# Prologue rework: Pool makes the repeated halves of the fp16 q/k split, key gates come from unnormalised k, and later norm statistics share block 0's rsqrt

A Trainium2 kernel in raw Bass, reviewed for correctness before it was run.

## The reference

~~~python
import numpy as np
import jax
import jax.numpy as jnp
def _softmax(x, axis=-1):
    return jax.nn.softmax(x, axis=axis)
def _gelu(x):
    return jax.nn.gelu(x, approximate=True)
def _silu(x):
    return jax.nn.silu(x)
def _sigmoid(x):
    return jax.nn.sigmoid(x)
def _layernorm(x, axis=-1, eps=1e-05):
    m = jnp.mean(x, axis=axis, keepdims=True)
    v = jnp.var(x, axis=axis, keepdims=True)
    return (x - m) / jnp.sqrt(v + eps)
def _scatter_add(tgt, idx, src, axis=0):
    return tgt.at[idx].add(src)
def _segment_sum(src, seg, n):
    return jax.ops.segment_sum(src, seg, n)
kernel_name = 'mk_sandwich_d1_jaxref_r8_2fe901'
def setup_inputs(seed: int=0):
    np.random.seed(seed)
    _w = jnp.asarray
    def _L0_attn_setup():
        import jax, jax.numpy as jnp
        import numpy as np
        DIM = 128
        HEADS = 16
        HEAD_DIM = DIM // HEADS
        THRESH = 0.29514
        SHARP = 15.0
        LN_EPS = 1e-05
        NORM_EPS = 1e-12
        def _l2norm(t):
            n = jnp.sqrt(jnp.sum(t * t, axis=-1, keepdims=True))
            return t / jnp.maximum(n, NORM_EPS)
        key = jax.random.key(seed)
        ks = jax.random.split(key, 8)
        s = 1.0 / np.sqrt(DIM)
        sg = 1.0 / np.sqrt(HEAD_DIM)
        return {'x': jax.random.normal(ks[0], (2, 256, DIM), dtype=jnp.float32), 'Wq': jax.random.uniform(ks[1], (DIM, DIM), jnp.float32, -s, s), 'Wk': jax.random.uniform(ks[2], (DIM, DIM), jnp.float32, -s, s), 'Wv': jax.random.uniform(ks[3], (DIM, DIM), jnp.float32, -s, s), 'gq': jax.random.uniform(ks[4], (HEAD_DIM,), jnp.float32, -sg, sg), 'gk': jax.random.uniform(ks[5], (HEAD_DIM,), jnp.float32, -sg, sg), 'Wo': jax.random.uniform(ks[6], (DIM, DIM), jnp.float32, -s, s), 'bo': jax.random.uniform(ks[7], (DIM,), jnp.float32, -s, s), 'ln_w': jnp.ones((DIM,), jnp.float32), 'ln_b': jnp.zeros((DIM,), jnp.float32)}
    _L0_attn_in = _L0_attn_setup()
    def _L0_ffn_setup():
        import jax, jax.numpy as jnp
        import numpy as np
        B, S, D, F, E, K = (4, 256, 128, 512, 8, 2)
        FS = 128
        LN_EPS = 1e-05
        def _swiglu(x, gu_w, dn_w):
            gate, up = jnp.split(x @ gu_w, 2, axis=-1)
            gate = jnp.clip(gate, -10.0, 10.0)
            return jax.nn.silu(gate) * up @ dn_w
        key = jax.random.key(seed)
        ks = jax.random.split(key, 6)
        s = 0.02
        return {'x': jax.random.normal(ks[0], (B, S, D), jnp.float32), 'ln_gamma': jnp.ones((D,), jnp.float32), 'ln_beta': jnp.zeros((D,), jnp.float32), 'router_w': jax.random.normal(ks[1], (D, E), jnp.float32) * s, 'gate_up_w': jax.random.normal(ks[2], (E, D, 2 * F), jnp.float32) * s, 'down_w': jax.random.normal(ks[3], (E, F, D), jnp.float32) * s, 'shared_gate_up_w': jax.random.normal(ks[4], (D, 2 * FS), jnp.float32) * s, 'shared_down_w': jax.random.normal(ks[5], (FS, D), jnp.float32) * s}
    _L0_ffn_in = _L0_ffn_setup()
    _d = {'L0_attn_x': _L0_attn_in['x'], 'L0_attn_Wq': _L0_attn_in['Wq'], 'L0_attn_Wk': _L0_attn_in['Wk'], 'L0_attn_Wv': _L0_attn_in['Wv'], 'L0_attn_gq': _L0_attn_in['gq'], 'L0_attn_gk': _L0_attn_in['gk'], 'L0_attn_Wo': _L0_attn_in['Wo'], 'L0_attn_bo': _L0_attn_in['bo'], 'L0_attn_ln_w': _L0_attn_in['ln_w'], 'L0_attn_ln_b': _L0_attn_in['ln_b'], 'L0_ffn_ln_gamma': _L0_ffn_in['ln_gamma'], 'L0_ffn_ln_beta': _L0_ffn_in['ln_beta'], 'L0_ffn_router_w': _L0_ffn_in['router_w'], 'L0_ffn_gate_up_w': _L0_ffn_in['gate_up_w'], 'L0_ffn_down_w': _L0_ffn_in['down_w'], 'L0_ffn_shared_gate_up_w': _L0_ffn_in['shared_gate_up_w'], 'L0_ffn_shared_down_w': _L0_ffn_in['shared_down_w']}
    _x0 = _d['L0_attn_x']
    _d['L0_attn_x'] = jax.random.normal(jax.random.fold_in(jax.random.key(seed), 1), (1, 2048, 128), dtype=_x0.dtype)
    del _x0
    return _d
def reference(L0_attn_x, L0_attn_Wq, L0_attn_Wk, L0_attn_Wv, L0_attn_gq, L0_attn_gk, L0_attn_Wo, L0_attn_bo, L0_attn_ln_w, L0_attn_ln_b, L0_ffn_ln_gamma, L0_ffn_ln_beta, L0_ffn_router_w, L0_ffn_gate_up_w, L0_ffn_down_w, L0_ffn_shared_gate_up_w, L0_ffn_shared_down_w):
    def _L0_attn_ref(x, Wq, Wk, Wv, gq, gk, Wo, bo, ln_w, ln_b):
        import jax, jax.numpy as jnp
        import numpy as np
        DIM = 128
        HEADS = 16
        HEAD_DIM = DIM // HEADS
        THRESH = 0.29514
        SHARP = 15.0
        LN_EPS = 1e-05
        NORM_EPS = 1e-12
        def _l2norm(t):
            n = jnp.sqrt(jnp.sum(t * t, axis=-1, keepdims=True))
            return t / jnp.maximum(n, NORM_EPS)
        B, T, D = x.shape
        mu = jnp.mean(x, axis=-1, keepdims=True)
        var = jnp.mean((x - mu) ** 2, axis=-1, keepdims=True)
        x_norm = (x - mu) / jnp.sqrt(var + LN_EPS) * ln_w + ln_b
        def split_heads(t):
            return t.reshape(B, T, HEADS, HEAD_DIM).transpose(0, 2, 1, 3)
        q = _l2norm(split_heads(x_norm @ Wq))
        k = _l2norm(split_heads(x_norm @ Wk))
        v = split_heads(x @ Wv)
        align = jnp.einsum('bhtd,bhsd->bhts', q, k)
        resonance = jax.nn.sigmoid((align - THRESH) * SHARP)
        gate_q = jnp.einsum('bhtd,d->bht', q, gq)
        gate_k = jnp.einsum('bhsd,d->bhs', k, gk)
        modulation = resonance * gate_q[..., :, None] * gate_k[..., None, :]
        collapse = jnp.einsum('bhts,bhsd->bhtd', modulation, v)
        collapse = collapse.transpose(0, 2, 1, 3).reshape(B, T, D)
        return collapse @ Wo + bo
    def _L0_ffn_ref(x, ln_gamma, ln_beta, router_w, gate_up_w, down_w, shared_gate_up_w, shared_down_w):
        import jax, jax.numpy as jnp
        import numpy as np
        B, S, D, F, E, K = (4, 256, 128, 512, 8, 2)
        FS = 128
        LN_EPS = 1e-05
        def _swiglu(x, gu_w, dn_w):
            gate, up = jnp.split(x @ gu_w, 2, axis=-1)
            gate = jnp.clip(gate, -10.0, 10.0)
            return jax.nn.silu(gate) * up @ dn_w
        b, s, d = x.shape
        xf = x.reshape(-1, d)
        mu = jnp.mean(xf, axis=-1, keepdims=True)
        var = jnp.var(xf, axis=-1, keepdims=True)
        xn = (xf - mu) * jax.lax.rsqrt(var + LN_EPS) * ln_gamma + ln_beta
        logits = xn @ router_w
        probs = jax.nn.softmax(logits, axis=-1)
        topv, topi = jax.lax.top_k(probs, K)
        topv = topv / jnp.sum(topv, axis=-1, keepdims=True)
        comb = jnp.sum(jax.nn.one_hot(topi, E, dtype=xn.dtype) * topv[..., None], axis=1)
        out = jnp.zeros_like(xf)
        for e in range(E):
            out = out + comb[:, e:e + 1] * _swiglu(xn, gate_up_w[e], down_w[e])
        out = out + _swiglu(xn, shared_gate_up_w, shared_down_w)
        return out.reshape(b, s, d)
    x = L0_attn_x
    x = x + _layernorm(_L0_attn_ref(_layernorm(x, axis=-1), L0_attn_Wq, L0_attn_Wk, L0_attn_Wv, L0_attn_gq, L0_attn_gk, L0_attn_Wo, L0_attn_bo, L0_attn_ln_w, L0_attn_ln_b), axis=-1)
    x = x + _layernorm(_L0_ffn_ref(_layernorm(x, axis=-1), L0_ffn_ln_gamma, L0_ffn_ln_beta, L0_ffn_router_w, L0_ffn_gate_up_w, L0_ffn_down_w, L0_ffn_shared_gate_up_w, L0_ffn_shared_down_w), axis=-1)
    return x
_drawn_inputs = setup_inputs
def setup_inputs(seed=0):
    import zlib
    import numpy as np
    out = dict(_drawn_inputs(seed))
    spreads = {'L0_attn_ln_w': (1.0, 0.2),
     'L0_attn_ln_b': (0.0, 0.1),
     'L0_ffn_ln_gamma': (1.0, 0.2),
     'L0_ffn_ln_beta': (0.0, 0.1)}
    factors = {}
    for name, (base, spread) in spreads.items():
        noise = np.random.default_rng([zlib.crc32(name.encode()), seed]).standard_normal(out[name].shape)
        drawn = base * np.exp(spread * noise) if base else spread * noise
        out[name] = jnp.asarray(drawn.astype(out[name].dtype))
    for name, factor in factors.items():
        out[name] = (out[name] * factor).astype(out[name].dtype)
    return out
~~~

## The kernel before

This version passed the check below.

Parts that the change does not touch are left out, as marked.

~~~python
from contextlib import ExitStack
import concourse.bass as bass
from concourse import mybir
P = 128
T = 2048
D = 128
H = 16
HD = D // H
SLOTS = 4
G = 4
NG = H // G
TB = 512
SUB = TB // P
NB = T // TB
ST = T // P
E = 8
F = 512
FC = F // P
NCH = E * FC + 1
GU = E * 2 * F + 2 * P
ROUNDS = NG * ST
LAG = 3
RING = LAG + 1
DEEP = 16
THRESH, SHARP, EPS, NORM_EPS = 0.29514, 15.0, 1e-5, 1e-12
QK_SCALE = 64.0
RSQRT_MAGIC = 1597463007.0
F32 = mybir.dt.float32
F32R = mybir.dt.float32r
F16 = mybir.dt.float16
BF16 = mybir.dt.bfloat16
I32 = mybir.dt.int32
U32 = mybir.dt.uint32
ALU = mybir.AluOpType
ACT = mybir.ActivationFunctionType
AX_X = mybir.AxisListType.X
C_ID, C_MA, C_MB, C_IO = 0, P, 2 * P, 3 * P
V_LNW, V_LNB, V_GAM, V_BET, V_GQ, V_GK, V_BO = 0, 1, 2, 3, 4, 5, 5 + HD
NCONST, NVEC = 3 * P + E, 5 + HD + D
BLK_STEPS = 93
TURN_ROUND, ROUTE_ROUND, FIRST_UNIT, LAST_UNIT, FINISH_ROUND = 8, 9, 10, 57, 61
PROJECT_ROUND = 62
PROLOGUE = [("project", 0), ("square", 0), ("project", 1), ("high", 0),
            ("square", 1), ("turn", 0), ("high", 1), ("project", 2), ("rounds", 2),
            ("square", 2), ("turn", 1), ("rounds", 1), ("high", 2), ("project", 3), ("rounds", 2),
            ("square", 3), ("turn", 2), ("rounds", 1), ("high", 3), ("rounds", 2), ("turn", 3)]
COMB_CHUNK = 1
def unit_round(c, part):
    return FIRST_UNIT + (3 * c + part) * (LAST_UNIT + 1 - FIRST_UNIT) // (3 * NCH)
def added_after(c):
    return c // FC if c % FC == FC - 1 or c == NCH - 1 else None
def build(nc, x, wqkv, vecs, consts, ident16, wo, router, gu, down, out):
    ctx = ExitStack()
    with ctx:
        def sb(name, shape, dt=F32):
            return ctx.enter_context(nc.sbuf_tensor(name, shape, dt))
        def sem(name):
            return ctx.enter_context(nc.semaphore(name))
        x_sb = sb("x_sb", [P, ST, D])
        const_sb = sb("const_sb", [P, NCONST])
        vec_sb = sb("vec_sb", [P, NVEC])
        id16 = sb("id16", [P, P], F16)
        w_qkv = sb("w_qkv", [P, 3 * D])
# ... lines 64 to 74 left out
        down_sb = sb("down_sb", [P, NCH, D])
        vg = sb("vg", [P, ST, H, HD])
        qT = sb("qT", [P, NG, TB], F16)
        coll = sb("coll", [P, NG, TB])
        gate_q = sb("gate_q", [P, TB])
        gq_parts = sb("gq_parts", [P, 8])
        gq16 = sb("gq16", [P, 3], BF16)
        gm_a = sb("gm_a", [P, P], BF16)
        gm_b = sb("gm_b", [P, P], BF16)
        gm_t = sb("gm_t", [P, P])
        sig_bias = sb("sig_bias", [P, 1])
        tok = sb("tok", [P, SUB, D])
        xn_hi = sb("xn_hi", [P, TB], F32R)
        xn_lo = sb("xn_lo", [P, TB], F32R)
        comb_all = sb("comb_all", [P, 2, TB])
        bst = sb("bst", [P, ST - SUB, 6])
        mv = sb("mv", [P, ST, 2])
        small = sb("small", [P, 3, SUB])
        var12 = sb("var12", [P, 2, ST])
        fac12 = sb("fac12", [P, 2, ST])
        fac_t = sb("fac_t", [P, 2, ST])
        fac2 = sb("fac2", [P, ST])
        logit = sb("logit", [P, SUB, E])
        top = sb("top", [P, SUB, 8])
        topi = sb("topi", [P, SUB, 8], U32)
        topf = sb("topf", [P, SUB, 2])
        pause = sb("pause", [P, 1])
        tdiff = sb("tdiff", [P, SUB])
        twt = sb("twt", [P, 2, SUB])
        hot = sb("hot", [P, 3, SUB, E])
        work = sb("work", [P, 12 * TB])
        gate_c = [work[:, n * TB:(n + 1) * TB] for n in (0, 1)]
        prod = [work[:, n * TB:(n + 1) * TB] for n in (2, 3)]
# ... lines 108 to 111 left out
        tmp = work[:, 10 * TB:11 * TB]
        xnT = work[:, 11 * TB:12 * TB]
        result = xnT.rearrange("p (s d) -> p s d", s=SUB)
        combT = tmp[0:E, :]
        hT = work[:, 0:TB]
        raw = [m.rearrange("p (s n) -> p s n", s=SUB)
               for m in (work[:, TB:4 * TB], coll[:, 0:3, :].rearrange("p g t -> p (g t)"))]
        q_out = comb_all[:].rearrange("p n t -> p (n t)").bitcast(F16).rearrange("p (g t) -> p g t", g=NG)
        qk = work[:, 4 * TB:6 * TB].rearrange("p (w n) -> p w n", w=2)
        sq = work[:, 6 * TB:8 * TB].rearrange("p (n d) -> p n d", d=HD)
        split = work[:, 8 * TB:12 * TB].bitcast(F16).rearrange(
            "p (w n s d) -> p w n s d", w=2, s=SLOTS, d=HD)
        ssq = sb("ssq", [P, 2, SUB * H])
        rn = sb("rn", [P, 2 * SUB * H])
        rn_t = sb("rn_t", [P, 2 * SUB * H])
        gk_s = sb("gk_s", [P, SUB * H])
        q_dram = nc.dram_tensor("q_dram", (NB, P, NG, TB), F16).ap()
        comb_dram = nc.dram_tensor("comb_dram", (E, TB), F32).ap()
        with (nc.sbuf_tensor("kT", [P, NG, T], F16) as kT, nc.sbuf_tensor("q_pad", [P, NG, G, TB], F16) as q_pad,
              nc.sbuf_tensor("res", [P, 2, G, TB], F32) as res):
            pass
        late_gu = sb("late_gu", [P, DEEP, 2, 2, P], F32R)
        late_down = sb("late_down", [P, DEEP, 2, P], F32R)
        S = ctx.enter_context(nc.psum_tensor("S", [P, G, TB], F32))
        AV = ctx.enter_context(nc.psum_tensor("AV", [P, TB], F32))
        GB = ctx.enter_context(nc.psum_tensor("GB", [P, TB], F32))
        UB = ctx.enter_context(nc.psum_tensor("UB", [P, TB], F32))
        OB = ctx.enter_context(nc.psum_tensor("OB", [P, TB], F32))
        ident = const_sb[:, C_ID:C_ID + P]
        iota = const_sb[:, C_IO:C_IO + E]
        def col(n):
            return vec_sb[:, n:n + 1]
        in_x = sem("in_x")
        in_xs = sem("in_xs")
        in_w = sem("in_w")
        in_down = sem("in_down")
# ... lines 148 to 150 left out
        bias_mm = sem("bias_mm")
        pro = sem("pro")
        h_ready = sem("h_ready")
        hT_mm = sem("hT_mm")
        hT_ready = sem("hT_ready")
        qkv_mm = sem("qkv_mm")
        raw_ready = sem("raw_ready")
        qk_ready = sem("qk_ready")
        sq_ready = sem("sq_ready")
        unit_ready = sem("unit_ready")
        hi_ready = sem("hi_ready")
        lo_ready = sem("lo_ready")
        vg_ready = sem("vg_ready")
        qk_tr = sem("qk_tr")
        qk_copied = sem("qk_copied")
        q_saved = sem("q_saved")
        q0_staged = sem("q0_staged")
        act_warm = sem("act_warm")
        q_staged = [sem(f"q_staged{g}") for g in range(NG)]
        gu_high = sem("gu_high")
        gu_split = sem("gu_split")
        down_high = sem("down_high")
        down_split = sem("down_split")
        score_mm = sem("score_mm")
        sig_done = sem("sig_done")
# ... lines 176 to 227 left out
        def comb_bank(i):
            return S[:, 3, :] if late(i) else GB[:]
        def rsqrt(link, v, y, t):
            link(nc.vector.tensor_scalar(t.bitcast(I32), v.bitcast(I32), 1, None, ALU.logical_shift_right))
            link(nc.vector.tensor_scalar(y.bitcast(I32), t.bitcast(I32), -1.0, RSQRT_MAGIC, ALU.mult, ALU.add))
# ... lines 233 to 236 left out
        class Steps:
            def __init__(self, eng, s, base):
                self.eng, self.s, self.base, self.n = eng, s, base, 0
            def count(self, ins):
                self.n += 1
                ins.then_inc(self.s, 1)
            def after(self, n):
                self.eng.wait_ge(self.s, self.base + n)
            def __call__(self, ins, alone=False):
                self.count(ins)
                self.eng.wait_ge(self.s, self.base + self.n)
                if alone:
                    self.eng.memset(pause[:], 0.0)
        def wait(eng, s, value):
            if not isinstance(value, int) or value > 0:
                eng.wait_ge(s, value)
        block = ctx.enter_context(nc.Block())
        @block.sync
        def _(sp):
            sp.dma_start(x_sb[:, 0:SUB, :], x[:, 0:SUB, :]).then_inc(in_x, 16)
            for dst, src in ((w_qkv, wqkv), (wo_sb, wo), (rw_sb, router)):
                sp.dma_start(dst[:], src).then_inc(in_w, 16)
            sp.dma_start(x_sb[:, SUB:ST, :], x[:, SUB:ST, :]).then_inc(in_xs, 16)
            sp.dma_start(gu_sb[:], gu).then_inc(in_gu, 16)
            sp.dma_start(down_sb[:], down).then_inc(in_down, 16)
# ... lines 262 to 266 left out
            for b in range(NB):
                sp.wait_ge(qk_copied, 4 * b + 2)
                sp.dma_start(q_dram[b], q_out if b else qT[:]).then_inc(q_saved, 16)
            def stage(i, g, nxt):
                sp.wait_ge(gateb_mm, i * NG + g + 1)
                if isinstance(nxt, int):
                    src = q_dram[nxt]
                else:
                    src = q_dram[bass.ds(nxt, 1)].rearrange("o p g t -> (o p) g t")
                for j in range(G):
                    r = slice(32 * j, 32 * j + 32)
                    sp.dma_start(q_pad[r, g, j, :], src[r, g, :]).then_inc(q_staged[g], 16)
                sp.dma_start(qT[:, g, :], src[:, g, :]).then_inc(q_staged[g], 16)
            def experts(i, attention):
                nxt = sp.snap((i + 1) % NB) if attention else None
                sp.wait_ge(combT_ready, i)
                sp.dma_start(comb_dram, combT).then_inc(comb_saved, 16)
                sp.wait_ge(comb_saved, i * 16)
                staged = 0
                for e in range(E):
                    while attention and e >= 2 and (staged + 1) * ST < unit_round(FC * (e - 1) - 1 + LAG, 1):
                        stage(i, staged, nxt)
                        staged += 1
                    if e >= 2:
                        sp.wait_ge(acc_ready, (i - 1) * (E + 1) + e - 1)
                    sp.dma_start(comb_all[:, e % 2, :], comb_dram[e, :].partition_broadcast(P)).then_inc(comb_in[e % 2], 16)
                for g in range(staged, NG if attention else 0):
                    stage(i, g, nxt)
                sp.wait_ge(out_ready, i)
                sp.dma_start(out[:, bass.ds((i - 1) * SUB, SUB), :], result).then_inc(out_saved, 16)
            sp.wait_ge(q_saved, 16 * NB)
            for g in range(NG):
                stage(0, g, 1)
            with sp.Fori(1, NB) as i:
                experts(i, True)
            experts(NB, False)
            sp.wait_ge(out_saved, 16 * (NB + 1))
            for g in range(NG):
                sp.wait_ge(q_staged[g], NB * 5 * 16)
        @block.gpsimd
        def _(pool):
            nc.gpsimd.memset(q_pad[:].rearrange("p g j t -> p (g j t)").bitcast(F32), 0.0).then_inc(zeroed, 1)
            pool.wait_ge(in_gu, 16)
            pool.wait_ge(in_down, 16)
            def split_gate_up(i, c):
                hi, lo = split_gu(i, c)
                w = gate_up_of(c)
                if not late(i):
                    nc.gpsimd.tensor_scalar(hi, w, 1.0, 0.0, ALU.mult, ALU.add).then_inc(gu_high, 1)
                pool.wait_ge(gu_high, (i - 1) * NCH + c + 1)
                nc.gpsimd.tensor_tensor(lo, w, hi.bitcast(F32), ALU.subtract).then_inc(gu_split, 1)
            def split_down(i, c):
                hi, lo = split_dn(i, c)
                w = down_sb[:, c, :]
                if not late(i):
                    nc.gpsimd.tensor_scalar(hi, w, 1.0, 0.0, ALU.mult, ALU.add).then_inc(down_high, 1)
                pool.wait_ge(down_high, (i - 1) * NCH + c + 1)
                nc.gpsimd.tensor_tensor(lo, w, hi.bitcast(F32), ALU.subtract).then_inc(down_split, 1)
            def experts(i):
                gu_ahead, down_ahead = (DEEP - 1, DEEP - RING - 1) if late(i) else (2, 0)
                for c in range(gu_ahead):
                    split_gate_up(i, c)
                for c in range(down_ahead):
                    split_down(i, c)
                for c in range(NCH):
                    n = (i - 1) * NCH + c
                    pool.wait_ge(prod_ready, n + 1)
                    pool.wait_ge(sg_ready, n + 1)
                    if c >= 2:
                        pool.wait_ge(hid_split, n - 1)
                    if c >= RING:
                        pool.wait_ge(down_mm, n - RING + 1)
                    nc.gpsimd.tensor_tensor(hid[c % 2], prod[c % 2], sg[c % 2], ALU.mult).then_inc(hid_ready, 1)
                    if c + gu_ahead < NCH:
                        split_gate_up(i, c + gu_ahead)
                    if c + down_ahead < NCH:
                        split_down(i, c + down_ahead)
            with pool.Fori(1, NB) as i:
                experts(i)
            pool.wait_ge(av_mm, NB * ROUNDS)
            for g in range(NG):
                pool.wait_ge(q_staged[g], NB * 5 * 16)
            experts(NB)
        @block.scalar
        def _(act):
            for dst, src in ((const_sb, consts), (vec_sb, vecs), (id16, ident16)):
                act.dma_start(dst[:], src).then_inc(in_w, 16)
            act.wait_ge(setup, 1)
            nc.scalar.activation(twt[:, 0, 0:1], sig_bias[:], ACT.Sigmoid).then_inc(act_warm, 1)
            def project(b):
                act.wait_ge(hT_mm, b + 1)
                nc.scalar.activation(hT, UB[:], ACT.Copy).then_inc(hT_ready, 1)
                if b >= 2:
                    act.wait_ge(vg_ready, b - 1)
                for j in range(SUB):
                    act.wait_ge(qkv_mm, b * SUB + j + 1)
                    nc.scalar.activation(raw[b % 2][:, j, :], (GB, OB)[j % 2][:, 0:3 * D], ACT.Copy).then_inc(raw_ready, 1)
            def square(b):
                act.wait_ge(qk_ready, b * SUB + SUB)
                nc.scalar.activation(sq, qk.rearrange("p w n -> p (w n)").rearrange("p (n d) -> p n d", d=HD),
                                     ACT.Square).then_inc(sq_ready, 1)
            def high_parts(b):
                act.wait_ge(unit_ready, b + 1)
                for w, slots in ((0, (0, 2)), (1, (0, 1))):
                    for s in slots:
                        nc.scalar.activation(split[:, w, :, s, :], qk[:, w, :].rearrange("p (n d) -> p n d", d=HD),
                                             ACT.Copy).then_inc(hi_ready, 1)
            def turn(b):
                for n in range(4):
                    dst = (q_out if b else qT[:]) if n < 2 else kT[:, :, b * TB:(b + 1) * TB]
                    g = 2 * (n % 2)
                    if n == 0 and b >= 2:
                        act.wait_ge(q_saved, b * 16)
                    act.wait_ge(qk_tr, b * 4 + n + 1)
                    nc.scalar.activation(dst[:, g:g + 2, :], (UB, OB)[n % 2][:].bitcast(F16).rearrange("p (g t) -> p g t", g=2),
                                         ACT.Copy).then_inc(qk_copied, 1)
            def silu(i, c):
                n = (i - 1) * NCH + c
                act.wait_ge(gate_clipped, n + 1)
# ... lines 386 to 388 left out
            def hidden_high(i, c):
                n = (i - 1) * NCH + c
                act.wait_ge(hid_ready, n + 1)
                if c >= LAG:
                    act.wait_ge(down_mm, n - LAG + 1)
                nc.scalar.activation(hid_hi[:, c % LAG], hid[c % 2], ACT.Copy).then_inc(hid_high, 1)
            def high_gate_up(i, c):
                nc.scalar.activation(split_gu(i, c)[0], gate_up_of(c), ACT.Copy).then_inc(gu_high, 1)
            def high_down(i, c):
                nc.scalar.activation(split_dn(i, c)[0], down_sb[:, c, :], ACT.Copy).then_inc(down_high, 1)
            def top_weights(i):
                act.wait_ge(diff_ready, i)
                nc.scalar.activation(twt[:, 0, :], tdiff[:], ACT.Sigmoid, scale=-1.0).then_inc(twt_ready, 1)
                nc.scalar.activation(twt[:, 1, :], tdiff[:], ACT.Sigmoid).then_inc(twt_ready, 1)
            def sigmoids(i, k):
                for half in (0, 1):
                    act.wait_ge(score_mm, i * 2 * ROUNDS + 2 * k + half + 1)
                    if half == 0:
                        wait(act, av_mm, i * ROUNDS + k - 1)
                    nc.scalar.activation(
                        res[:, k % 2, 2 * half:2 * half + 2, :].rearrange("p h t -> p (h t)"),
                        S[:, 2 * half:2 * half + 2, :].rearrange("p h t -> p (h t)"), ACT.Sigmoid,
                        bias=-SHARP * THRESH, scale=SHARP / (QK_SCALE * QK_SCALE)).then_inc(sig_done, 1)
            def rounds(i, experts, first=0):
                for k in range(first, ROUNDS):
# ... lines 414 to 451 left out
        def _(pe):
# ... lines 453 to 455 left out
            def project_qkv(b):
                pe.wait_ge(h_ready, b * SUB + SUB)
                wait(pe, qk_copied, 4 * (b - 1))
                for j in range(SUB):
                    mm = nc.tensor.transpose(UB[:, j * P:(j + 1) * P], tok[:, j, :], ident)
                mm.then_inc(hT_mm, 1)
                pe.wait_ge(hT_ready, b + 1)
                if b == 0:
                    pe.wait_ge(setup, 5)
                for j in range(SUB):
                    if j >= 2:
                        pe.wait_ge(raw_ready, b * SUB + j - 1)
                    nc.tensor.matmul((GB, OB)[j % 2][:, 0:3 * D], hT[:, j * P:(j + 1) * P], w_qkv[:],
                                     start=True, stop=True).then_inc(qkv_mm, 1)
            def turn_qk(b, projected):
                pe.wait_ge(raw_ready, projected * SUB)
                pe.wait_ge(hi_ready, b * 4 + 4)
                for n in range(4):
                    pe.wait_ge(lo_ready, b * 2 + n // 2 + 1)
                    if n >= 2:
                        pe.wait_ge(qk_copied, b * 4 + n - 1)
                    bank = (UB, OB)[n % 2][:].bitcast(F16)
                    for gg in (0, 1):
                        for j in range(SUB):
                            first = j * H + (2 * (n % 2) + gg) * G
                            mm = nc.tensor.transpose(
                                bank[:, gg * TB + j * P:gg * TB + (j + 1) * P],
                                split[:, n // 2, first:first + G, :, :].rearrange("p n s d -> p (n s d)"), id16[:])
                    mm.then_inc(qk_tr, 1)
            def scores(i, k):
                g, s = k // ST, k % ST
                if isinstance(i, int) and i == 0:
                    pe.wait_ge(qk_copied, 4 * (s // SUB + 1))
# ... lines 489 to 491 left out
                for j in range(G):
                    if j % 2 == 0:
                        wait(pe, sig_done, i * 2 * ROUNDS + 2 * k + j // 2 - 1)
                    mm = nc.tensor.matmul(S[:, j, :], kT[:, g, s * P:(s + 1) * P], q_pad[:, g, j, :], start=True, stop=True)
                    if j % 2 == 1:
                        mm.then_inc(score_mm, 1)
            def values(i, k):
                g, s = k // ST, k % ST
                if s == 0:
                    wait(pe, coll_ready, i * NG + g)
                if isinstance(i, int) and i == 0:
                    pe.wait_ge(vg_ready, s // SUB + 1)
                for j in range(G):
                    if j % 2 == 0:
                        pe.wait_ge(sig_done, i * 2 * ROUNDS + 2 * k + j // 2 + 1)
                    mm = nc.tensor.matmul(AV[32 * j:32 * j + HD, :], vg[:, s, G * g + j, :], res[:, k % 2, j, :],
                                          start=s == 0, stop=s == ST - 1)
                mm.then_inc(av_mm, 1)
            def gate_rows(i, g, before):
# ... lines 511 to 548 left out
            def gate_up(i, c, part, gate_reader):
# ... lines 550 to 564 left out
                else:
                    pe.wait_ge(prod_ready, n - 1 if late(i) else n)
                three_passes(up_bank(i, c), hi[:, 1], lo[:, 1], xn_hi[:], xn_lo[:]).then_inc(up_mm, 1)
                if c == COMB_CHUNK:
# ... lines 569 to 571 left out
            def hidden_out(i, c):
# ... lines 573 to 575 left out
                if c % FC == 0 and c > 0:
                    pe.wait_ge(acc_ready, (i - 1) * (E + 1) + (e - 1 if late(i) else e))
                hi, lo = split_dn(i, c)
                three_passes(out_bank(i, e), hi, lo, hid_hi[:, c % LAG], hid_lo[:, c % LAG],
                             c % FC == 0, added_after(c) is not None).then_inc(down_mm, 1)
            def turn_out(i):
                pe.wait_ge(acc_ready, i * (E + 1))
# ... lines 583 to 613 left out
            for what, b in PROLOGUE:
# ... lines 615 to 619 left out
                elif what == "rounds":
                    for k in range(done, done + b):
                        scores(0, k)
                        if k > 0:
                            values(0, k - 1)
                    done += b
            rounds(0, False, done)
            with pe.Fori(1, NB) as i:
                rounds(i, True)
# ... lines 629 to 639 left out
        def _(dve):
# ... lines 641 to 644 left out
            s_var, s_t, s_fac = (small[:, n, :] for n in range(3))
            def stats(link, src, first=0, count=SUB):
                for j in range(count):
                    ins = v.bn_stats(bst[:, j, :], src(j))
                    if j < count - 1:
                        link.count(ins)
                    else:
                        link(ins, alone=True)
                aggregate(link, first, count)
            def aggregate(link, first=0, count=SUB):
                for j in range(count):
                    ins = v.bn_aggr(mv[:, first + j, :], bst[:, j, :])
                    if j < count - 1:
                        link.count(ins)
                    else:
                        link(ins)
            def variance(link, out, j0, j1, second):
                e = (1.0 + EPS, EPS * EPS) if second else (1.0, EPS)
                link(v.tensor_scalar(out, mv[:, j0:j1, 1], *e, ALU.mult, ALU.add))
            link = Steps(dve, pro, 0)
            def norms(j0, j1):
                stats(link, lambda j: x_sb[:, j0 + j, :], j0, j1 - j0)
                for n in (0, 1):
                    variance(link, var12[:, n, j0:j1], j0, j1, n)
                rsqrt(link, var12[:, :, j0:j1], fac12[:, :, j0:j1], fac_t[:, :, j0:j1])
                link(v.tensor_tensor(fac2[:, j0:j1], fac12[:, 0, j0:j1], var12[:, 0, j0:j1], ALU.mult))
                link(v.tensor_tensor(fac2[:, j0:j1], fac2[:, j0:j1], fac12[:, 1, j0:j1], ALU.mult))
            def tokens(b):
                wait(dve, hT_mm, b)
                for j in range(b * SUB, (b + 1) * SUB):
                    v.tensor_scalar(tok[:, j % SUB, :], x_sb[:, j, :], mv[:, j, 0:1], fac12[:, 0, j:j + 1],
                                    ALU.subtract, ALU.mult).then_inc(h_ready, 1)
            def set_up():
                dve.wait_ge(in_w, 6 * 16)
                v.tensor_copy(lnb_all[:], col(V_LNB).to_broadcast([P, P])).then_inc(setup, 1)
                dve.wait_ge(bias_mm, 1)
                v.tensor_copy(b_qk[:], GB[:, 0:2 * D]).then_inc(setup, 1)
                v.tensor_scalar(w_qkv[:, 0:2 * D], w_qkv[:, 0:2 * D], col(V_LNW), None, ALU.mult).then_inc(setup, 1)
            def gate_weights():
                v.tensor_copy(gq16[:, 0:1], col(V_GQ)).then_inc(setup, 1)
                dve.wait_ge(setup, 6)
                link(v.tensor_tensor(gq_parts[:, 0:1], col(V_GQ), gq16[:, 0:1], ALU.subtract))
                link(v.tensor_copy(gq16[:, 1:2], gq_parts[:, 0:1]))
                link(v.tensor_tensor(gq_parts[:, 1:2], gq_parts[:, 0:1], gq16[:, 1:2], ALU.subtract))
                link(v.tensor_copy(gq16[:, 2:3], gq_parts[:, 1:2]))
                link(v.tensor_copy(gq_parts[:, 2:5], gq16[:, 0:3]))
                link(v.tensor_scalar(gm_t[:], const_sb[:, C_MA:C_MA + P], gq_parts[:, 2:3], None, ALU.mult))
                v.scalar_tensor_tensor(out=gm_a[:], in0=const_sb[:, C_MB:C_MB + P], scalar=gq_parts[:, 3:4], in1=gm_t[:],
                                       op0=ALU.mult, op1=ALU.add).then_inc(setup, 1)
                v.tensor_scalar(gm_b[:], const_sb[:, C_MA:C_MA + P], gq_parts[:, 4:5], None, ALU.mult).then_inc(setup, 1)
            unit_k = qk[:, 1, :].rearrange("p (n d) -> p n d", d=HD)
            unit_q = qk[:, 0, :].rearrange("p (n d) -> p n d", d=HD)
            def unit(b):
                wait(dve, hi_ready, b * 4)
                for j in range(SUB):
                    dve.wait_ge(raw_ready, b * SUB + j + 1)
                    v.scalar_tensor_tensor(
                        out=qk[:, :, j * D:(j + 1) * D], in0=raw[b % 2][:, j, 0:2 * D].rearrange("p (w n) -> p w n", w=2),
                        scalar=fac2[:, b * SUB + j:b * SUB + j + 1], in1=b_qk[:].rearrange("p (w n) -> p w n", w=2),
                        op0=ALU.mult, op1=ALU.add).then_inc(qk_ready, 1)
                dve.wait_ge(qk_ready, b * SUB + SUB)
                dve.wait_ge(sq_ready, b + 1)
                ss = ssq[:].rearrange("p w n -> p (w n)")
                link(v.tensor_reduce(ss, sq, AX_X, ALU.add))
                link(v.tensor_scalar(ss, ss, NORM_EPS * NORM_EPS, None, ALU.max))
                rsqrt(link, ss, rn[:], rn_t[:])
                link(v.tensor_scalar(rn[:], rn[:], QK_SCALE, None, ALU.mult))
                both = qk.rearrange("p w n -> p (w n)").rearrange("p (n d) -> p n d", d=HD)
                v.tensor_tensor(both, both, rn[:].unsqueeze(2).to_broadcast([P, 2 * SUB * H, HD]), ALU.mult).then_inc(unit_ready, 1)
                dve.wait_ge(unit_ready, b + 1)
            def gated_values(b):
                gk = vec_sb[:, V_GK:V_GK + HD].unsqueeze(1).to_broadcast([P, SUB * H, HD])
                link(v.tensor_tensor(sq[:, 0:SUB * H, :], unit_k, gk, ALU.mult))
                link(v.tensor_reduce(gk_s[:], sq[:, 0:SUB * H, :], AX_X, ALU.add))
                link(v.tensor_scalar(gk_s[:], gk_s[:], 1.0 / QK_SCALE, None, ALU.mult))
                v.tensor_tensor(vg[:, b * SUB:(b + 1) * SUB, :, :],
                                raw[b % 2][:, :, 2 * D:3 * D].rearrange("p s (h d) -> p s h d", d=HD),
                                gk_s[:].rearrange("p (s h) -> p s h", s=SUB).unsqueeze(3).to_broadcast([P, SUB, H, HD]),
                                ALU.mult).then_inc(vg_ready, 1)
            def low_parts(b):
                dve.wait_ge(hi_ready, b * 4 + 4)
                for w, of, los in ((0, unit_q, (1, 3)), (1, unit_k, (2, 3))):
                    link(v.tensor_tensor(split[:, w, :, los[0], :], of, split[:, w, :, 0, :], ALU.subtract))
                    v.tensor_copy(split[:, w, :, los[1], :], split[:, w, :, los[0], :]).then_inc(lo_ready, 1)
            dve.wait_ge(in_x, 16)
            norms(0, SUB)
            tokens(0)
            set_up()
            dve.wait_ge(in_xs, 16)
            norms(SUB, ST)
            tokens(1)
            for b in range(NB):
                unit(b)
                if b + 2 < NB:
                    tokens(b + 2)
                gated_values(b)
                low_parts(b)
            gate_weights()
            def collapse(i, g):
                dve.wait_ge(av_mm, i * ROUNDS + (g + 1) * ST)
                dve.wait_ge(gateb_copied, i * NG + g + 1)
                if g == 0:
                    wait(dve, proj_mm, i)
                v.tensor_tensor(coll[:, g, :], AV[:], gate_q[:], ALU.mult).then_inc(coll_ready, 1)
            def attention_out(i, link):
                dve.wait_ge(proj_mm, i)
                sums = []
                for j in range(SUB + 1):
                    if j < SUB:
                        link.count(v.tensor_tensor(tok[:, j, :], OB[:, j * D:(j + 1) * D], vec_sb[:, V_BO:V_BO + D], ALU.add))
                        sums.append(link.n)
                    if j > 0:
                        link.after(sums[j - 1])
                        link.count(v.bn_stats(bst[:, j - 1, :], tok[:, j - 1, :]))
                link.after(link.n)
                dve.memset(pause[:], 0.0)
                aggregate(link)
                variance(link, s_var, 0, SUB, False)
                rsqrt(link, s_var, s_fac, s_t)
                for j in range(SUB):
                    ins = v.tensor_scalar(tok[:, j, :], tok[:, j, :], mv[:, j, 0:1], s_fac[:, j:j + 1], ALU.subtract, ALU.mult)
                    if j < SUB - 1:
                        link.count(ins)
                    else:
                        link(ins)
                link(v.tensor_tensor(x1, tok[:], x_sb[:, bass.ds((i - 1) * SUB, SUB), :], ALU.add))
                stats(link, lambda j: x1[:, j, :])
                variance(link, s_var, 0, SUB, True)
                rsqrt(link, s_var, s_fac, s_t)
                for j in range(SUB):
                    ins = v.tensor_scalar(tok[:, j, :], x1[:, j, :], mv[:, j, 0:1], s_fac[:, j:j + 1], ALU.subtract, ALU.mult)
                    if j < SUB - 1:
                        link.count(ins)
                    else:
                        ins.then_inc(n2_ready, 1)
            def expert_in(i):
                dve.wait_ge(n2_mm, i)
                dve.wait_ge(out_saved, i * 16)
                v.tensor_scalar(xnT, UB[:], col(V_GAM), col(V_BET), ALU.mult, ALU.add).then_inc(xn_ready, 1)
                dve.wait_ge(xn_ready, i * 3 - 2)
                v.tensor_copy(xn_hi[:], xnT).then_inc(xn_ready, 1)
                dve.wait_ge(xn_ready, i * 3 - 1)
                v.tensor_tensor(xn_lo[:], xnT, xn_hi[:].bitcast(F32), ALU.subtract).then_inc(xn_ready, 1)
            def choose(i, link):
                dve.wait_ge(router_mm, i)
                link(v.tensor_copy(logit[:], GB[:, 0:SUB * E].rearrange("p (s e) -> p s e", s=SUB)), alone=True)
                for j in range(SUB):
# ... lines 792 to 794 left out
                    else:
                        link(ins)
                v.tensor_tensor(tdiff[:], top[:, :, 1], top[:, :, 0], ALU.subtract).then_inc(diff_ready, 1)
                for j in range(SUB):
                    ins = v.max_index(topi[:, j, :], top[:, j, :], logit[:, j, :])
# ... lines 800 to 807 left out
            def combine(i, link):
                dve.wait_ge(twt_ready, i * 2)
                for n in (0, 1):
                    link(v.tensor_tensor(hot[:, n], hot[:, n], twt[:, n, :].unsqueeze(2).to_broadcast([P, SUB, E]), ALU.mult))
                v.tensor_tensor(hot[:, 2], hot[:, 0], hot[:, 1], ALU.add).then_inc(comb_ready, 1)
            def keep_comb(i):
                dve.wait_ge(combT_mm, i)
# ... lines 815 to 828 left out
            def hidden_low(i, c):
                dve.wait_ge(hid_high, (i - 1) * NCH + c + 1)
                v.tensor_tensor(hid_lo[:, c % LAG], hid[c % 2], hid_hi[:, c % LAG].bitcast(F32), ALU.subtract).then_inc(hid_split, 1)
            def drain(i, n, link):
                c = NCH - LAG + n
# ... lines 834 to 849 left out
            def add_expert(i, e, link):
# ... lines 851 to 856 left out
                elif e < E:
                    link(v.tensor_tensor(tmp, out_bank(i, e), comb_all[:, e % 2, :], ALU.mult))
                    dve.wait_ge(acc_ready, n + e)
                    v.tensor_tensor(acc, acc, tmp, ALU.add).then_inc(acc_ready, 1)
                else:
                    dve.wait_ge(acc_ready, n + e)
                    v.tensor_tensor(acc, acc, out_bank(i, e), ALU.add).then_inc(acc_ready, 1)
            def finish(i, link):
                dve.wait_ge(fin_mm, i)
# ... lines 866 to 868 left out
                for j in range(SUB):
                    v.tensor_scalar(tok[:, j, :], UB[:, j * P:(j + 1) * P], mv[:, j, 0:1], s_fac[:, j:j + 1],
                                    ALU.subtract, ALU.mult).then_inc(fin_read, 1)
                dve.wait_ge(fin_read, i * SUB)
                v.tensor_tensor(result, tok[:], x1, ALU.add).then_inc(out_ready, 1)
            def gates(i, g):
                dve.wait_ge(gateb_mm, i * NG + g + 1)
                wait(dve, coll_ready, i * NG + g)
                v.tensor_scalar(gate_q[:], GB[:], 1.0 / QK_SCALE, None, ALU.mult).then_inc(gateb_copied, 1)
            def rounds(i, experts):
                link = Steps(dve, blk, (i - 1) * BLK_STEPS) if experts else None
# ... lines 880 to 917 left out
def _layout(inputs):
# ... lines 919 to 926 left out
    gq = np.tile(a["attn_gq"], P // HD)[:, None]
# ... lines 928 to 941 left out
def kernel(**inputs):
# ... lines 943 to 948 left out
    for name, a in _layout(inputs).items():
        a = _np.ascontiguousarray(a)
        arrays[f"in_{name}"] = a
        args.append(nc.dram_tensor(f"in_{name}", a.shape, _mybir.dt.from_np(a.dtype), kind="ExternalInput").ap())
    args.append(nc.dram_tensor("out_0", (P, ST, D), _mybir.dt.float32, kind="ExternalOutput").ap())
# ... lines 954 to 958 left out
~~~

## The change

The change shortens the DVE and ACT work in the prologue that normalises q and k. ACT writes one high copy per operand, DVE one low copy, and Pool duplicates both into the remaining slots. The key gate is summed from unnormalised k while ACT squares, then multiplied by the reciprocal norm. The variances of token tiles 4 to 15 move into `unit(0)`, where their reciprocal square root shares one chain with the q/k norms.

~~~diff
--- before.py
+++ after.py
@@ -33,8 +33,9 @@
 U32 = mybir.dt.uint32
 ALU = mybir.AluOpType
 ACT = mybir.ActivationFunctionType
 AX_X = mybir.AxisListType.X
+LOW_SLOT, HIGH_AGAIN, LOW_AGAIN = (1, 2), (2, 1), (3, 3)
 C_ID, C_MA, C_MB, C_IO = 0, P, 2 * P, 3 * P
 V_LNW, V_LNB, V_GAM, V_BET, V_GQ, V_GK, V_BO = 0, 1, 2, 3, 4, 5, 5 + HD
 NCONST, NVEC = 3 * P + E, 5 + HD + D
 BLK_STEPS = 93
@@ -89,11 +90,11 @@
         comb_all = sb("comb_all", [P, 2, TB])
         bst = sb("bst", [P, ST - SUB, 6])
         mv = sb("mv", [P, ST, 2])
         small = sb("small", [P, 3, SUB])
-        var12 = sb("var12", [P, 2, ST])
-        fac12 = sb("fac12", [P, 2, ST])
-        fac_t = sb("fac_t", [P, 2, ST])
+        var12_0 = sb("var12_0", [P, 2, SUB])
+        fac12_0 = sb("fac12_0", [P, 2, SUB])
+        fac_t = sb("fac_t", [P, 2, SUB])
         fac2 = sb("fac2", [P, ST])
         logit = sb("logit", [P, SUB, E])
         top = sb("top", [P, SUB, 8])
         topi = sb("topi", [P, SUB, 8], U32)
@@ -120,11 +121,14 @@
         qk = work[:, 4 * TB:6 * TB].rearrange("p (w n) -> p w n", w=2)
         sq = work[:, 6 * TB:8 * TB].rearrange("p (n d) -> p n d", d=HD)
         split = work[:, 8 * TB:12 * TB].bitcast(F16).rearrange(
             "p (w n s d) -> p w n s d", w=2, s=SLOTS, d=HD)
-        ssq = sb("ssq", [P, 2, SUB * H])
-        rn = sb("rn", [P, 2 * SUB * H])
-        rn_t = sb("rn_t", [P, 2 * SUB * H])
+        NQK, NL = 2 * SUB * H, 2 * (ST - SUB)
+        ssq = sb("ssq", [P, NQK + NL])
+        rn = sb("rn", [P, NQK + NL])
+        rn_t = sb("rn_t", [P, NQK + NL])
+        var12_l, fac12_l = (m[:, NQK:NQK + NL].rearrange("p (n s) -> p n s", n=2) for m in (ssq, rn))
+        gk_prod = sb("gk_prod", [P, SUB * H, HD])
         gk_s = sb("gk_s", [P, SUB * H])
         q_dram = nc.dram_tensor("q_dram", (NB, P, NG, TB), F16).ap()
         comb_dram = nc.dram_tensor("comb_dram", (E, TB), F32).ap()
         with (nc.sbuf_tensor("kT", [P, NG, T], F16) as kT, nc.sbuf_tensor("q_pad", [P, NG, G, TB], F16) as q_pad,
@@ -159,8 +163,9 @@
         sq_ready = sem("sq_ready")
         unit_ready = sem("unit_ready")
         hi_ready = sem("hi_ready")
         lo_ready = sem("lo_ready")
+        repeated = sem("repeated")
         vg_ready = sem("vg_ready")
         qk_tr = sem("qk_tr")
         qk_copied = sem("qk_copied")
         q_saved = sem("q_saved")
@@ -305,8 +310,14 @@
                 sp.wait_ge(q_staged[g], NB * 5 * 16)
         @block.gpsimd
         def _(pool):
             nc.gpsimd.memset(q_pad[:].rearrange("p g j t -> p (g j t)").bitcast(F32), 0.0).then_inc(zeroed, 1)
+            for b in range(NB):
+                for done, src, dst in ((hi_ready, (0, 0), HIGH_AGAIN), (lo_ready, LOW_SLOT, LOW_AGAIN)):
+                    for w in (0, 1):
+                        pool.wait_ge(done, b * 2 + w + 1)
+                        nc.gpsimd.tensor_scalar(split[:, w, :, dst[w], :], split[:, w, :, src[w], :], 1.0, 0.0,
+                                                ALU.mult, ALU.add).then_inc(repeated, 1)
             pool.wait_ge(in_gu, 16)
             pool.wait_ge(in_down, 16)
             def split_gate_up(i, c):
                 hi, lo = split_gu(i, c)
@@ -366,12 +377,11 @@
                 nc.scalar.activation(sq, qk.rearrange("p w n -> p (w n)").rearrange("p (n d) -> p n d", d=HD),
                                      ACT.Square).then_inc(sq_ready, 1)
             def high_parts(b):
                 act.wait_ge(unit_ready, b + 1)
-                for w, slots in ((0, (0, 2)), (1, (0, 1))):
-                    for s in slots:
-                        nc.scalar.activation(split[:, w, :, s, :], qk[:, w, :].rearrange("p (n d) -> p n d", d=HD),
-                                             ACT.Copy).then_inc(hi_ready, 1)
+                for w in (0, 1):
+                    nc.scalar.activation(split[:, w, :, 0, :], qk[:, w, :].rearrange("p (n d) -> p n d", d=HD),
+                                         ACT.Copy).then_inc(hi_ready, 1)
             def turn(b):
                 for n in range(4):
                     dst = (q_out if b else qT[:]) if n < 2 else kT[:, :, b * TB:(b + 1) * TB]
                     g = 2 * (n % 2)
@@ -468,11 +478,12 @@
                     nc.tensor.matmul((GB, OB)[j % 2][:, 0:3 * D], hT[:, j * P:(j + 1) * P], w_qkv[:],
                                      start=True, stop=True).then_inc(qkv_mm, 1)
             def turn_qk(b, projected):
                 pe.wait_ge(raw_ready, projected * SUB)
-                pe.wait_ge(hi_ready, b * 4 + 4)
+                pe.wait_ge(hi_ready, b * 2 + 2)
                 for n in range(4):
                     pe.wait_ge(lo_ready, b * 2 + n // 2 + 1)
+                    pe.wait_ge(repeated, b * 4 + n // 2 + 3)
                     if n >= 2:
                         pe.wait_ge(qk_copied, b * 4 + n - 1)
                     bank = (UB, OB)[n % 2][:].bitcast(F16)
                     for gg in (0, 1):
@@ -661,19 +672,24 @@
             def variance(link, out, j0, j1, second):
                 e = (1.0 + EPS, EPS * EPS) if second else (1.0, EPS)
                 link(v.tensor_scalar(out, mv[:, j0:j1, 1], *e, ALU.mult, ALU.add))
             link = Steps(dve, pro, 0)
-            def norms(j0, j1):
+            def norm12(j0, j1):
+                if j1 <= SUB:
+                    return var12_0[:, :, j0:j1], fac12_0[:, :, j0:j1]
+                return var12_l[:, :, j0 - SUB:j1 - SUB], fac12_l[:, :, j0 - SUB:j1 - SUB]
+            def variances(j0, j1):
                 stats(link, lambda j: x_sb[:, j0 + j, :], j0, j1 - j0)
                 for n in (0, 1):
-                    variance(link, var12[:, n, j0:j1], j0, j1, n)
-                rsqrt(link, var12[:, :, j0:j1], fac12[:, :, j0:j1], fac_t[:, :, j0:j1])
-                link(v.tensor_tensor(fac2[:, j0:j1], fac12[:, 0, j0:j1], var12[:, 0, j0:j1], ALU.mult))
-                link(v.tensor_tensor(fac2[:, j0:j1], fac2[:, j0:j1], fac12[:, 1, j0:j1], ALU.mult))
+                    variance(link, norm12(j0, j1)[0][:, n, :], j0, j1, n)
+            def second_factors(j0, j1):
+                var, fac = norm12(j0, j1)
+                link(v.tensor_tensor(fac2[:, j0:j1], fac[:, 0, :], var[:, 0, :], ALU.mult))
+                link(v.tensor_tensor(fac2[:, j0:j1], fac2[:, j0:j1], fac[:, 1, :], ALU.mult))
             def tokens(b):
                 wait(dve, hT_mm, b)
                 for j in range(b * SUB, (b + 1) * SUB):
-                    v.tensor_scalar(tok[:, j % SUB, :], x_sb[:, j, :], mv[:, j, 0:1], fac12[:, 0, j:j + 1],
+                    v.tensor_scalar(tok[:, j % SUB, :], x_sb[:, j, :], mv[:, j, 0:1], norm12(j, j + 1)[1][:, 0, :],
                                     ALU.subtract, ALU.mult).then_inc(h_ready, 1)
             def set_up():
                 dve.wait_ge(in_w, 6 * 16)
                 v.tensor_copy(lnb_all[:], col(V_LNB).to_broadcast([P, P])).then_inc(setup, 1)
@@ -694,48 +710,54 @@
                 v.tensor_scalar(gm_b[:], const_sb[:, C_MA:C_MA + P], gq_parts[:, 4:5], None, ALU.mult).then_inc(setup, 1)
             unit_k = qk[:, 1, :].rearrange("p (n d) -> p n d", d=HD)
             unit_q = qk[:, 0, :].rearrange("p (n d) -> p n d", d=HD)
             def unit(b):
-                wait(dve, hi_ready, b * 4)
+                wait(dve, hi_ready, b * 2)
                 for j in range(SUB):
                     dve.wait_ge(raw_ready, b * SUB + j + 1)
                     v.scalar_tensor_tensor(
                         out=qk[:, :, j * D:(j + 1) * D], in0=raw[b % 2][:, j, 0:2 * D].rearrange("p (w n) -> p w n", w=2),
                         scalar=fac2[:, b * SUB + j:b * SUB + j + 1], in1=b_qk[:].rearrange("p (w n) -> p w n", w=2),
                         op0=ALU.mult, op1=ALU.add).then_inc(qk_ready, 1)
                 dve.wait_ge(qk_ready, b * SUB + SUB)
+                gk = vec_sb[:, V_GK:V_GK + HD].unsqueeze(1).to_broadcast([P, SUB * H, HD])
+                link(v.tensor_tensor(gk_prod[:], unit_k, gk, ALU.mult))
+                link(v.tensor_reduce(gk_s[:], gk_prod[:], AX_X, ALU.add))
+                if b == 0:
+                    dve.wait_ge(in_xs, 16)
+                    variances(SUB, ST)
                 dve.wait_ge(sq_ready, b + 1)
-                ss = ssq[:].rearrange("p w n -> p (w n)")
+                ss, y, t = ssq[:, 0:NQK], rn[:, 0:NQK], rn_t[:, 0:NQK]
                 link(v.tensor_reduce(ss, sq, AX_X, ALU.add))
                 link(v.tensor_scalar(ss, ss, NORM_EPS * NORM_EPS, None, ALU.max))
-                rsqrt(link, ss, rn[:], rn_t[:])
-                link(v.tensor_scalar(rn[:], rn[:], QK_SCALE, None, ALU.mult))
+                if b == 0:
+                    rsqrt(link, ssq[:], rn[:], rn_t[:])
+                else:
+                    rsqrt(link, ss, y, t)
+                link.count(v.tensor_tensor(gk_s[:], gk_s[:], y[:, NQK // 2:NQK], ALU.mult))
+                link(v.tensor_scalar(t, y, QK_SCALE, None, ALU.mult))
                 both = qk.rearrange("p w n -> p (w n)").rearrange("p (n d) -> p n d", d=HD)
-                v.tensor_tensor(both, both, rn[:].unsqueeze(2).to_broadcast([P, 2 * SUB * H, HD]), ALU.mult).then_inc(unit_ready, 1)
-                dve.wait_ge(unit_ready, b + 1)
+                v.tensor_tensor(both, both, t.unsqueeze(2).to_broadcast([P, NQK, HD]), ALU.mult).then_inc(unit_ready, 1)
             def gated_values(b):
-                gk = vec_sb[:, V_GK:V_GK + HD].unsqueeze(1).to_broadcast([P, SUB * H, HD])
-                link(v.tensor_tensor(sq[:, 0:SUB * H, :], unit_k, gk, ALU.mult))
-                link(v.tensor_reduce(gk_s[:], sq[:, 0:SUB * H, :], AX_X, ALU.add))
-                link(v.tensor_scalar(gk_s[:], gk_s[:], 1.0 / QK_SCALE, None, ALU.mult))
                 v.tensor_tensor(vg[:, b * SUB:(b + 1) * SUB, :, :],
                                 raw[b % 2][:, :, 2 * D:3 * D].rearrange("p s (h d) -> p s h d", d=HD),
                                 gk_s[:].rearrange("p (s h) -> p s h", s=SUB).unsqueeze(3).to_broadcast([P, SUB, H, HD]),
                                 ALU.mult).then_inc(vg_ready, 1)
             def low_parts(b):
-                dve.wait_ge(hi_ready, b * 4 + 4)
-                for w, of, los in ((0, unit_q, (1, 3)), (1, unit_k, (2, 3))):
-                    link(v.tensor_tensor(split[:, w, :, los[0], :], of, split[:, w, :, 0, :], ALU.subtract))
-                    v.tensor_copy(split[:, w, :, los[1], :], split[:, w, :, los[0], :]).then_inc(lo_ready, 1)
+                for w, of in ((0, unit_q), (1, unit_k)):
+                    dve.wait_ge(hi_ready, b * 2 + w + 1)
+                    v.tensor_tensor(split[:, w, :, LOW_SLOT[w], :], of, split[:, w, :, 0, :], ALU.subtract).then_inc(lo_ready, 1)
             dve.wait_ge(in_x, 16)
-            norms(0, SUB)
+            variances(0, SUB)
+            rsqrt(link, var12_0[:], fac12_0[:], fac_t[:])
+            second_factors(0, SUB)
             tokens(0)
             set_up()
-            dve.wait_ge(in_xs, 16)
-            norms(SUB, ST)
-            tokens(1)
             for b in range(NB):
                 unit(b)
+                if b == 0:
+                    second_factors(SUB, ST)
+                    tokens(1)
                 if b + 2 < NB:
                     tokens(b + 2)
                 gated_values(b)
                 low_parts(b)
~~~

## The check

The check is the build for the chip, then a run in the instruction-level simulator with its race detector on. The run must end, and the outputs must be finite and agree with the reference within bounds. The ways it can end:

A. it passes
B. a data race: two accesses to the same memory (SBUF, PSUM or DRAM) that nothing orders, a PSUM bank conflict among them
C. a semaphore race: a wait that different increments can meet, or an increment or clear that is not ordered with a wait and can change what the wait sees
D. deadlock or hang: instructions wait on each other for ever, whether the build finds the cycle, the simulator stops, or the run times out
E. NaN or inf turns up in an output or on the way
F. wrong values: finite, but they differ from the reference by more than the check allows
G. a read of memory that was never written or still holds another tile's data, or an access out of bounds
H. the build refuses the kernel: no space, an operand or instruction that the hardware rules do not allow, or a check of the builder such as low-precision accumulation
I. the chip stops the program with an error

## The review, before the run

**Slots.** Before, w=0 held high in 0,2 and low in 1,3; w=1 held high in 0,1 and low in 2,3. `LOW_SLOT, HIGH_AGAIN, LOW_AGAIN = (1, 2), (2, 1), (3, 3)` reproduces that. Multiplying fp16 by 1.0 and adding 0.0 keeps every nonzero value exactly.

**Counts.** Per block, `hi_ready` rises by 2 (ACT), `lo_ready` by 2 (DVE) and `repeated` by 4 (Pool: high w0, high w1, low w0, low w1). PE waits `hi_ready` 2b+2, `lo_ready` 2b+n//2+1 and `repeated` 4b+n//2+3. So n=0,1 need Pool's third copy and n=2,3 its fourth. Each semaphore has one incrementing engine.

**Reuse of `split`.** ACT runs `("turn", b)` before `("high", b+1)`, and `turn` waits `qk_tr` 4b+4. Those transposes waited on `lo_ready` and `repeated`, so every DVE and Pool access of block b precedes ACT's next write to slot 0. DVE and Pool then wait on the new `hi_ready`. Within one block Pool writes slot 2 while DVE writes slot 1 for w=0, and slot 1 while DVE writes slot 2 for w=1. These are interleaved 16-byte runs and share no bytes. Later users of `work` follow PE's turn 3.

**Deadlock.** `tokens(1)` now follows `unit(0)`. `unit(0)` needs `raw_ready` 4 and `sq_ready` 1. ACT supplies both from `project 0` and `square 0`, which precede `project 1` in `PROLOGUE`. DVE then gives `h_ready` 8, PE gives `hT_mm` 2, and `tokens(2)` proceeds. `low_parts(0)` needs ACT's `high 0`, which follows `project 1` and needs nothing further from DVE. Pool's copies stand before its wait on `in_gu`, so the cold start has no cycle.

**Shared rsqrt.** NQK=128 and NL=24, so the buffers have 152 columns. At b=0 all 152 `ssq` columns are written first: 128 by the reduce and max, 24 by `variances(SUB, ST)`. Later blocks touch only `0:NQK`, so `fac12_l` survives for `tokens(2)` and `tokens(3)`. `norm12` selects columns j-4 correctly for j of 4 and above. `fac2` for tiles 4 to 15 is linked before `unit(1)` reads it.

**Gate.** The old value was sum(64·k·r·gk)/64; the new one is sum(k·gk)·r. `y[:, NQK // 2:NQK]` is the k half. The `link.count` on `gk_s` is covered by the next `link`, whose wait includes that increment. `gk_prod` is separate from `sq`, so it cannot collide with ACT's square. In-place scaling of `qk` waits for `sq_ready` and follows the linked product.

**Removed wait.** `dve.wait_ge(unit_ready, b + 1)` is gone. `low_parts` still sees finished `qk`, because `hi_ready` implies ACT waited on `unit_ready`. `gated_values` reads no `qk`. `rn_t` is rewritten only after that same chain.

**Least trusted place.** `low_parts(b)` now ends with an unwaited `tensor_tensor` that reads `unit_k`. `unit(b + 1)` then writes `qk` after waits on `hi_ready` and `raw_ready` only, and neither covers `lo_ready`. The old code had a `link` there. This is a write after a read on one in-order engine: the later instruction's writes follow the earlier one's reads in the FIFO. It is not the read-after-write hazard that the Trainium skill's VectorE page measured as stale. Still, `gates` waits on `coll_ready` for just such a case on `gate_q`, so a strict detector could object. `gk_s` has a similar reuse, but waits on later DVE instructions stand between, as before.

**Space.** `gk_prod` adds 2 KiB per partition; the norm buffers roughly cancel. Visible buffers plus a guess for the omitted ones come to about 205,000 bytes, against about 208 KiB usable according to the Trainium skill's SBUF page. It should fit, though the omitted lines leave some doubt. One extra semaphore is harmless.

Chances: A 60%, B 25%, C 1%, D 3%, E 1%, F 4%, G 1%, H 4%, I 1%.

Forecast: A.

## The result

The version failed with a data race.

~~~text
RaceCondition: Single-core race (core 0)
WRITE(work) without proper synchronization with prior op READ(work) which is DVE instruction #96, but this WRITE is only synchronized with DVE instructions through #89.
Prior Instruction I-6247 : DVE TensorTensor wait:S[hi_ready]>=2 out=[dt.float16@work_set+10256:[[12288, 128], [32, 64], [1, 8]]] in=[dt.float32@work_set+2560:[[6144, 128], [1, 512]], dt.float16@work_set+10240:[[12288, 128], [32, 64], [1, 8]]] op=AluOpType.subtract  update:S[lo_ready]++1
Current Instruction I-6250 : DVE TensorScalarPtr wait:S[raw_ready]>=5 out=[dt.float32@work_set+2048:[[6144, 128], [512, 2], [1, 128]]] in=[dt.float32@coll_set:[[2048, 128], [1, 256]], dt.float32@fac2_set+4:[[16, 128], [1, 1]], dt.float32@b_qk_set:[[256, 128], [1, 256]]] op0=AluOpType.mult reverse0=False op1=AluOpType.add reverse1=False apply_transpose=False is_tensor_scalar_addr=False is_scalar_tensor_tensor=True is_tensor_tensor_scan=False negate_second_output=False  update:S[qk_ready]++1
~~~

## The repair

A later version passed the same check. Against the failing version:

~~~diff
--- before.py
+++ after.py
@@ -706,18 +706,19 @@
                 link(v.tensor_copy(gq_parts[:, 2:5], gq16[:, 0:3]))
                 link(v.tensor_scalar(gm_t[:], const_sb[:, C_MA:C_MA + P], gq_parts[:, 2:3], None, ALU.mult))
                 v.scalar_tensor_tensor(out=gm_a[:], in0=const_sb[:, C_MB:C_MB + P], scalar=gq_parts[:, 3:4], in1=gm_t[:],
                                        op0=ALU.mult, op1=ALU.add).then_inc(setup, 1)
                 v.tensor_scalar(gm_b[:], const_sb[:, C_MA:C_MA + P], gq_parts[:, 4:5], None, ALU.mult).then_inc(setup, 1)
             unit_k = qk[:, 1, :].rearrange("p (n d) -> p n d", d=HD)
             unit_q = qk[:, 0, :].rearrange("p (n d) -> p n d", d=HD)
             def unit(b):
                 wait(dve, hi_ready, b * 2)
+                wait(dve, lo_ready, b * 2)
                 for j in range(SUB):
                     dve.wait_ge(raw_ready, b * SUB + j + 1)
                     v.scalar_tensor_tensor(
                         out=qk[:, :, j * D:(j + 1) * D], in0=raw[b % 2][:, j, 0:2 * D].rearrange("p (w n) -> p w n", w=2),
                         scalar=fac2[:, b * SUB + j:b * SUB + j + 1], in1=b_qk[:].rearrange("p (w n) -> p w n", w=2),
                         op0=ALU.mult, op1=ALU.add).then_inc(qk_ready, 1)
                 dve.wait_ge(qk_ready, b * SUB + SUB)
                 gk = vec_sb[:, V_GK:V_GK + HD].unsqueeze(1).to_broadcast([P, SUB * H, HD])
                 link(v.tensor_tensor(gk_prod[:], unit_k, gk, ALU.mult))
~~~

## Why

**The two instructions.** Both are on DVE, so no other engine is involved.

The prior one waits `hi_ready>=2`. It reads fp32 `work` at 2560, which is 5·TB, the k half of `qk`. It writes fp16 at 10256 = 8192 + 2048 + 2·8, which is `split`, w=1, slot 2. That is the second subtract of `low_parts(0)`, since `b * 2 + w + 1` is 2 for b=0, w=1.

The current one waits `raw_ready>=5`, reads `fac2` at 4 and writes fp32 `work` at 2048 = 4·TB. The pattern is two rows of 128, 512 apart. That is `unit(1)` with j=0, writing `qk[:, :, j * D:(j + 1) * D]`. Its second row starts at 2560 and overwrites k values that the subtract reads.

**Why nothing orders them.** The subtract reports completion only through `lo_ready`. Before its write, `unit(1)` waits for `hi_ready` 2 and `raw_ready` 5.

- `hi_ready` 2 comes from ACT's `high_parts(0)`, which follows `unit_ready` 1, the end of `unit(0)`.
- `raw_ready` 5 comes from `project(1)`. PE waits there for `h_ready` 8, the end of `tokens(1)`. Its `qk_copied` wait has value 4·(1−1) = 0 and is skipped, so no `lo_ready` lies behind it.

The program order on DVE after `unit(0)` is `second_factors`, `tokens(1)` (4 instructions), `tokens(2)` (4), the `vg` product (1) and two subtracts. Taking the second subtract as #96 and counting back, the last of `tokens(1)` is #89. This matches "only synchronized with DVE instructions through #89". It assumes that the numbering skips pure waits, which the message does not state.

**What the change removed.** Previously each subtract stood inside `link(...)`, which makes DVE wait until `pro` has counted it. The unwaited instruction at the end was the `tensor_copy`, which read only `split`, not `qk`. Moving the copies to Pool removed the tail, and `link` was replaced by a bare `.then_inc(lo_ready, 1)`. The subtract, a reader of `qk`, became the unwaited end of the block.

**Repair.** The only line is `wait(dve, lo_ready, b * 2)` at the head of `unit(b)`. `lo_ready` rises by 2 per block and only DVE increments it. So the values 2, 4 and 6 for b=1, 2, 3 mean that both subtracts of every earlier block have completed. For b=0 the helper skips the wait.

The line adds a true completion edge between the reads and the overwrite, so it cures the missing order. It cannot deadlock: the increments it awaits belong to earlier DVE instructions. The diff has no unrelated line.

**What is not settled.** The report names one pair. The first subtract, reading `unit_q`, lacks the same edge. By the code, blocks 2 and 3 had the same gap: `project(2)` and `project(3)` depend on `qk_copied` 4 and 8, which reach only the subtracts of blocks 0 and 1. Neither was shown by a run of the failing version. The repaired version passing shows that the rest of the rework meets the check.

## On a chip

Nothing shown settles whether a chip would be harmed: the skill's VectorE page measures stale results for a same-engine read after a write with no semaphore, but not for this write after a read. VectorE's queue is a strict FIFO, but that page also says that a next instruction that is not held may start before the pipe empties, so the code had no completion guarantee here and the proven objection is the checker's.

## The review in hindsight

The review named the exact place and the exact waits: "neither covers `lo_ready`. The old code had a `link` there." It gave a data race 25% and still forecast that the version passes.

The wrong step was: "This is a write after a read on one in-order engine: the later instruction's writes follow the earlier one's reads in the FIFO." It let queue order stand for synchronisation in the forecast, although the review itself noted that a strict detector could object. Showing that the hazard differs from a measured read after write did not show that it is exempt.

The code pointed the other way. `wait(dve, coll_ready, i * NG + g)` in `gates` makes a DVE write of `gate_q` follow an earlier DVE read of it, and the review cited that line. The old `low_parts` likewise waited on each subtract through `link`. A version that passed kept such waits, and the change deleted one with no replacement. That was reason enough to choose B.

The rest of the trace, including counts, slot layout, the shared rsqrt and the absence of a cycle, agrees with the repaired version passing.

## What to carry to other kernels

When a change drops a wait-for-completion wrapper or moves the last instruction of a stage to another engine, find which instruction is now the unwaited tail and which buffers it reads. Then check that the next overwrite of each of those buffers follows a wait that covers that tail, on the value that a semaphore reaches through that tail's own completion increment or, as for `gk_s` here, through those of later compute instructions of the same engine, or an explicit drain. In this run the race detector demanded a completion edge for a write after a read although both instructions were on DVE, so queue order alone does not close the question.
